# A change to a kernel

A Trainium2 kernel in raw Bass. Each change is traced through the code before it is run; then its result is given, and at the end why.

## The inputs

From the reference program:

~~~python
kernel_name = 'mk_seq_postln_d1_jaxref_r4_0086e5'
~~~

The reference program's inputs, by name, type and shape:

~~~text
L0_attn_q: float32 [1, 4096, 256]
L0_attn_in_proj_weight: float32 [768, 256]
L0_attn_in_proj_bias: float32 [768]
L0_attn_out_w: float32 [256, 256]
L0_attn_out_b: float32 [256]
L0_attn_rel_pe: float32 [129, 16]
L0_ffn_wqkv: float32 [2, 256, 1536]
L0_ffn_q_scale: float32 [2, 64]
L0_ffn_k_scale: float32 [2, 64]
L0_ffn_wo: float32 [2, 512, 256]
L0_ffn_ln_g: float32 [2, 256]
L0_ffn_ln_b: float32 [2, 256]
L0_ffn_w1: float32 [2, 256, 1364]
L0_ffn_b1: float32 [2, 1364]
L0_ffn_w2: float32 [2, 682, 256]
L0_ffn_b2: float32 [2, 256]
~~~

## The kernel

This version passes the check below. Parts that the changes do not touch are left out, as marked.

~~~python
from contextlib import ExitStack
import concourse.bass as bass
from concourse import mybir
F32 = mybir.dt.float32
BF16 = mybir.dt.bfloat16
ACT = mybir.ActivationFunctionType
ALU = mybir.AluOpType
AX = mybir.AxisListType
P = 128
N = 4096
E = 256
KE = E // P
TILES = N // P
LN_EPS = 1e-5
HEADS = 16
D = E // HEADS
CLIP = 64
GROUP = P // D
CH = 512
CHUNKS = N // CH
TPC = CH // P
Q_PARTS = (0, 0, 0, 1, 1, 2)
K_RUNS = (3, 2, 1)
TERMS = len(Q_PARTS)
ROWS = TERMS * D
MROWS = 2
VW = D + 1
WIN_TILES = TILES + TPC - 1
SLAB = 2 * P
PAD = CLIP
PAIRS = TILES // 2
QUADS = TILES // 4
BLOCK_U = SLAB // CHUNKS
BLOCK_W = BLOCK_U - 1 + P
UG = BLOCK_U // 2
def project_heads(nc, x_T, w_in_T, b_in, pe_edges, q_stack, k_parts, v_wide):
    with ExitStack() as ctx:
        sb = lambda name, shape, dt=F32: ctx.enter_context(nc.sbuf_tensor(name, shape, dt))
        sem = lambda name: ctx.enter_context(nc.semaphore(name))
# ... lines 40 to 44 left out
        bias = sb("unit_bias", [P, 6])
        x_in = sb("x_in", [P, 2, KE, CH])
# ... lines 47 to 69 left out
        block = ctx.enter_context(nc.Block())
# ... lines 71 to 132 left out
        def _(act):
# ... lines 134 to 138 left out
            with act.Fori(0, CHUNKS) as n:
# ... lines 140 to 154 left out
                ins.then_inc(v_staged, 1)
        @block.vector
        def _(dve):
# ... lines 158 to 162 left out
            for unit in range(2):
                for side in range(2):
                    ins = dve.tensor_tensor(bias[:, 2 + 2 * unit + side:3 + 2 * unit + side],
                                            qk_bias[:, 2 + unit:3 + unit], edges[:, 1 - side:2 - side],
                                            ALU.add)
            ins.then_inc(bias_made, 1)
            with dve.Fori(0, CHUNKS) as n:
                for v in range(6):
# ... lines 171 to 173 left out
                    dve.wait_ge(rest_done, n * 6 + v + 7)
                    dve.tensor_copy(part[:, 1, v, :], rest[:, v % 2, :]).then_inc(mid_done, 1)
# ... lines 176 to 183 stand in the diff
        sb = lambda name, shape, dt=F32: ctx.enter_context(nc.sbuf_tensor(name, shape, dt))
        ps = lambda name, shape, dt=F32: ctx.enter_context(nc.psum_tensor(name, shape, dt))
# ... lines 186 to 195 stand in the diff
        R_COLS = 3 * P - 1 - PAD
        L_COLS = 3 * P - 1 - 3 * PAD
        ext = sb("table_ext", [D, R_COLS + L_COLS])
        ext_rest = sb("table_rest", [D, R_COLS + L_COLS])
        ext_part = sb("table_part", [D, 3, R_COLS + L_COLS], BF16)
# ... lines 201 to 208 stand in the diff
        inv_sum = sb("inv_sum", [P, TPC, 1])
        scores = [ps(f"scores{i}", [P, 2, CH]) for i in range(2)]
        out_ps = ps("out_ps", [P, CH])
        max_ps = [ps(f"max_ps{i}", [P, CH]) for i in range(2)]
        small_ps = ps("small_ps", [P, CH])
# ... lines 214 to 216 left out
        table_ready = sem("table_ready")
        cleared = sem("cleared")
        ident_ready = sem("ident_ready")
# ... lines 220 to 227 stand in the diff
        max_ready = sem("max_ready")
        max_read = sem("max_read")
        max_step = sem("max_step")
        max_cut = sem("max_cut")
        max_rows = sem("max_rows")
        max_placed = sem("max_placed")
        scores_ready = sem("scores_ready")
        near_added = sem("near_added")
        exp_done = sem("exp_done")
        pv_done = sem("pv_done")
        out_copied = sem("out_copied")
        out_summed = sem("out_summed")
        norm_step = sem("norm_step")
        normed = sem("normed")
        block = ctx.enter_context(nc.Block())
        def place(n):
            return n // CHUNKS, n % CHUNKS
        @block.sync
        def _(sp):
            sp.dma_start(table_raw[:], rel_T).then_inc(consts_in, 16)
            sp.dma_start(ident_f[:], ident).then_inc(consts_in, 16)
            sp.dma_start(sum_sel[:], part_sum).then_inc(consts_in, 16)
            def load_keys(n, par, j):
                h, c = place(n)
                a, b, _ = PIECES[j]
                row = 0
                for run in K_RUNS:
                    rows = run * D
                    sp.dma_start(keys[par][row:row + rows, a * P:b * P],
                                 k_parts[bass.ds(h, 1), 0:rows, bass.ds(c * CH + a * P, (b - a) * P)]
                                 ).then_inc(keys_in[par][j], 16)
                    row += rows
            def load_queries(n, par):
# ... lines 261 to 277 stand in the diff
                for which in range(run):
                    sp.dma_start(ext_rows[row:row + D, :], ext_part[:, which, :]
                                 ).then_inc(table_rows_in, 16)
                    row += D
# ... lines 282 to 287 stand in the diff
                    load_queries(n + 2, par)
                    sp.wait_ge(pv_done, n * QUADS + QUADS + 2)
                    load_values(n + 2, par)
        @block.gpsimd
        def _(pool):
            for i in range(2):
# ... lines 294 to 330 stand in the diff
                        if a <= last_tile < b or (g == 0 and j == 0):
                            pe.wait_ge(keys_in[par][j], (n // 2) * 48 + 48)
                pe.wait_ge(max_read, n * MAX_GROUPS + k + 1)
# ... lines 334 to 340 stand in the diff
                    mm = pe.matmul(bank[:, pos * P:(pos + 1) * P], near_window[par][:, slab, u:u + P],
                                   ident_b[:], start=False, stop=i == len(near) - 1)
                mm.then_inc(max_ready, 1)
            def max_to_rows(n, par):
                pe.wait_ge(max_cut, n + 3)
                for t in range(TPC):
# ... lines 347 to 366 stand in the diff
                    pe.wait_ge(out_copied, n)
                pe.wait_ge(exp_done, n * PAIRS + 2 * q + 4)
                for i in range(4):
                    mm = pe.matmul(out_ps[32 * i:32 * i + VW, :], values[par][:, 4 * q + i, :],
# ... lines 371 to 384 stand in the diff
                for t in range(TPC):
# ... lines 386 to 446 stand in the diff
            act.sem_inc(exp_done, 2)
            def keep_bias(block_no, half):
                h, b = place(block_no)
                act.wait_ge(bias_ready, block_no * 2 + half + 1)
# ... lines 451 to 476 stand in the diff
            dve.sem_inc(max_cut, 2)
            dve.sem_inc(pv_done, 2)
            dve.memset(out_ps[:], 0.0).then_inc(ident_ready, 1)
            for i in range(2):
                dve.memset(keys[i][ROWS:ROWS + MROWS, :], 1.0).then_inc(ident_ready, 1)
            dve.wait_ge(consts_in, 48)
            dve.tensor_copy(ident_b[:], ident_f[:]).then_inc(ident_ready, 1)
            spans = ((0, PAD, 0, None), (PAD, 2 * CLIP - 1, 1, None), (PAD + 2 * CLIP - 1, P, 2 * CLIP, None),
                     (R_COLS, P, 0, None), (R_COLS + P, CLIP - 1, 1, None))
            for start, width, first, _ in spans:
                if first in (0, 2 * CLIP):
                    src = table_raw[:, first:first + 1].to_broadcast([D, width])
                else:
                    src = table_raw[:, first:first + width]
                ins = dve.tensor_copy(ext[:, start:start + width], src)
            ins.then_inc(max_step, 1)
# ... lines 493 to 507 left out
            for b in range(CHUNKS):
                if (b + 1) * BLOCK_U <= PAD + P:
                    first = P - 1 + PAD - b * BLOCK_U - (BLOCK_U - 1)
                else:
                    first = R_COLS + SLAB - 1 - b * BLOCK_U - (BLOCK_U - 1)
                ins = dve.tensor_copy(table[:, b, :], ext_rows[:, first:first + BLOCK_W])
            ins.then_inc(table_ready, 1)
            SETUP = 3
            def near_add(n, s):
                h, c = place(n)
                spans = {0: [(0, 0, 192, 1, 64), (1, 0, 320, 2, 0)],
                         1: [(0, 192, 448, 3, 0), (1, 320, 512, 4, 0)],
                         2: [(0, 448, 512, 5, 0)],
                         15: [(1, 0, 64, 0, 192)]}[s]
                if s == 0:
                    spans = [(0, 0, 192, 1, 64), (1, 64, 320, 2, 0)]
                dve.wait_ge(scores_ready, n * PAIRS + s + 1)
                for tile, a, b, slab, u in spans:
                    part = scores[s % 2][:, tile, a:b]
                    ins = dve.tensor_tensor(part, part,
# ... lines 528 to 583 stand in the diff
        a, b = stats[:, :, 1], stats[:, :, 4]
        dve.tensor_tensor(mean, a, b, ALU.add).then_inc(step, 1)
        dve.tensor_tensor(scratch, a, b, ALU.subtract).then_inc(step, 1)
        dve.wait_ge(step, first + 2)
        dve.tensor_scalar(mean, mean, 0.5, None, ALU.mult).then_inc(step, 1)
        dve.tensor_tensor(scratch, scratch, scratch, ALU.mult).then_inc(step, 1)
        dve.tensor_tensor(rstd, stats[:, :, 2], stats[:, :, 5], ALU.add).then_inc(step, 1)
        dve.wait_ge(step, first + 5)
        dve.tensor_scalar(scratch, scratch, 0.25, LN_EPS, ALU.mult, ALU.add).then_inc(step, 1)
        dve.wait_ge(step, first + 6)
        dve.scalar_tensor_tensor(out=rstd, in0=rstd, scalar=1.0 / E, in1=scratch, op0=ALU.mult,
                                 op1=ALU.add).then_inc(step, 1)
    if pool is not None:
# ... lines 597 to 603 stand in the diff
        weights = sb("out_weights", [P, KE, E])
        bias = sb("out_bias", [1, E])
        ones_row = sb("join_ones", [1, P])
# ... lines 607 to 612 stand in the diff
        joined = [ctx.enter_context(nc.psum_tensor(f"join_joined{i}", [P, CH], F32)) for i in range(2)]
        consts_in = sem("join_consts")
        ones_set = sem("join_ones_set")
        x_in = sem("join_x_in")
        picked = sem("picked")
# ... lines 618 to 620 left out
        summed = sem("summed")
        counted = sem("counted")
        step = sem("join_step")
        normed = sem("join_normed")
        copied = sem("join_copied")
        block = ctx.enter_context(nc.Block())
        @block.sync
        def _(sp):
# ... lines 629 to 635 stand in the diff
        @block.gpsimd
        def _(pool):
            pool.memset(expo[:], -0.5).then_inc(ones_set, 1)
            pool.sem_inc(tile_turned, 2)
            with pool.Fori(0, TILES // 2) as m:
# ... lines 641 to 647 stand in the diff
        def _(pe):
            pe.wait_ge(consts_in, 48)
            pe.wait_ge(ones_set, 2)
            with pe.Fori(0, TILES // 2) as m:
                for par in range(2):
                    t = m * 2 + par
                    pe.wait_ge(picked, t + 1)
# ... lines 655 to 660 left out
                    pe.wait_ge(summed, t + 1)
# ... lines 662 to 667 left out
        def _(act):
            act.preload_act_table(ACT.Exp)
            act.sem_inc(tile_kept, 2)
            with act.Fori(0, TILES // 2) as m:
                for par in range(2):
                    t = m * 2 + par
                    act.wait_ge(tile_turned, t + 3)
                    act.wait_ge(summed, t + 1)
                    act.activation(tile_T[:, par, :], turned[par][:, 0:E], ACT.Copy).then_inc(tile_kept, 1)
        @block.vector
        def _(dve):
            dve.memset(ones_row[:], 1.0).then_inc(ones_set, 1)
            dve.sem_inc(summed, 2)
            dve.wait_ge(x_in, 16)
            with dve.Fori(0, TILES // 2) as m:
                for par in range(2):
# ... lines 684 to 690 stand in the diff
            end = layernorm_params(dve, None, stats, mean[:], rstd[:], scratch[:], expo, step, 0)
            dve.wait_ge(step, end)
            normalise(dve, tokens, mean, rstd, normed)
def normalise(dve, tokens, mean, rstd, normed):
    with dve.Fori(0, TILES) as t:
        tile = tokens[:, bass.ds(t, 1), :]
        dve.tensor_scalar(tile, tile, mean[:, bass.ds(t, 1)], rstd[:, bass.ds(t, 1)],
                          ALU.subtract, ALU.mult).then_inc(normed, 1)
DEPTH = 2
LHEADS = 8
LD = 64
INNER = LHEADS * LD
KI = INNER // P
HID = 682
HT = -(-HID // P)
HTAIL = HID - (HT - 1) * P
# ... lines 707 to 714 stand in the diff
        sem = lambda name: ctx.enter_context(nc.semaphore(name))
        bank = [ctx.enter_context(nc.psum_tensor(f"bank{i}", [P, CH], F32)) for i in range(4, 8)]
        quad = ctx.enter_context(nc.psum_tensor("quad", [P, 4, CH], F32))
        wqkv = sb("wqkv", [P, KE, 3 * INNER])
        wo = sb("wo", [P, KI, E])
        w1 = sb("w1", [P, KE, 2 * HID])
        w2 = sb("w2", [P, HT, E])
        b2 = sb("b2", [1, E])
# ... lines 723 to 729 left out
        tile_in = [sb(f"win_tile{i}", [P, E]) for i in range(2)]
# ... lines 731 to 737 left out
        turn = sb("turn", [P, 4 * LD])
# ... lines 739 to 742 left out
        top = sb("top", [P, LHEADS])
# ... lines 744 to 774 left out
        block = ctx.enter_context(nc.Block())
# ... lines 776 to 1090 left out
        def _(dve):
# ... lines 1092 to 1170 left out
            def batch(b, g, more):
                for i in range(HT):
# ... lines 1173 to 1176 left out
                    dve.scalar_tensor_tensor(out=hidden[0:rows, i, :], in0=quad[0:rows, 2 * (i % 2), :],
                                             scalar=b1[0:rows, 0, i:i + 1], in1=gate[0:rows, i % 2, :],
                                             op0=ALU.add, op1=ALU.mult).then_inc(S.hidden_ready, 1)
# ... lines 1180 to 1185 left out
                ins.then_inc(S.batch_done, 1)
# ... lines 1187 to 1200 left out
            with dve.Fori(0, TILES) as t:
                tile = tokens[:, bass.ds(t, 1), :]
                dve.tensor_tensor(tile, tile, rot[:, bass.ds(t, 1), :], ALU.add).then_inc(S.end_added, 1)
                dve.wait_ge(S.end_added, t + 1)
                dve.bn_stats(end_stats[:, bass.ds(t, 1), :], tokens[:, bass.ds(t, 1), :]).then_inc(S.end_counted, 1)
# ... lines 1206 to 1209 left out
            normalise(dve, tokens, end_mean, end_rstd, S.end_normed)
def build(nc, ins, out):
    q_stack = nc.dram_tensor("q_stack", [HEADS, ROWS, N], BF16, kind="Internal").ap()
    k_parts = nc.dram_tensor("k_parts", [HEADS, 3 * D, 2 * N], BF16, kind="Internal").ap()
# ... lines 1214 to 1224 stand in the diff
    import numpy as np
    f = np.float32
    half = np.arange(0, LD, 2, dtype=f)
    inv_freq = f(1.0) / np.power(f(10000.0), half / f(LD), dtype=f)
    t = np.arange(N, dtype=f)
    freqs = t[:, None] * inv_freq[None, :]
    base = (half + f(0.4 * LD)) / f(1.4 * LD)
    power = (t - f(N // 2)) / f(P // 2)
# ... lines 1233 to 1240 left out
    part_sum = np.zeros((P, VW), f)
# ... lines 1242 to 1256 left out
        "pe_edges": np.tile(pe[::2 * CLIP], (1, GROUP)), "rel_T": pe.T,
# ... lines 1258 to 1264 left out
    ins, feed = {}, {}
# ... lines 1266 to 1268 left out
        ins[name] = nc.dram_tensor(f"in_{name}", a.shape, mybir.dt.from_np(a.dtype), kind="ExternalInput").ap()
# ... lines 1270 to 1273 left out
~~~

## The check

Each version is built for the chip and then run in the instruction-level simulator with its race detector on. The run must end, and the outputs must be finite and agree with the reference within bounds. A version can fail by a data race, a semaphore race, a deadlock, NaN or inf, wrong values, a read of memory that it has not written, or a refusal by the build. The simulator fills memory that was never written with NaN and refuses most reads of bytes that still belong to an earlier tile. The race detector takes semaphore waits and drains, with what follows from them, as order. Queue order serves between TensorE's matmuls and transposes, except in the row-tile case below; on another engine it does not order a compute instruction's write after an earlier compute instruction's read, whatever the distance. It also counts as data races, when nothing orders them, two engines on one PSUM bank and 32-partition quadrant, reads included; two matmuls from different row tiles of one tiling mode into one bank and quadrant; and two Pool instructions in which different Q7 cores both read or both write the same 16 partitions, the cores being counted from each operand's start partition. A wait on an engine's compute instruction covers its earlier compute instructions. Most reads of SBUF or PSUM bytes last written under another tensor's name are refused, padding included.

## Change 1, to the kernel above

~~~diff
--- before.py
+++ after.py
@@ -176,8 +176,11 @@
                     dve.wait_ge(mid_done, n * 6 + v + 1)
                     dve.tensor_tensor(part[:, 2, v, :], rest[:, v % 2, :], part[:, 1, v, :], ALU.subtract
                                       ).then_inc(low_done, 1)
+def same(pool, out, in_, ones):
+    return pool.tensor_tensor(out, in_, ones[:].to_broadcast(list(in_.shape)), ALU.mult)
 def attend(nc, q_stack, k_parts, v_wide, rel_T, ident, part_sum, attn):
     NEXT_GEN = CHUNKS + 1
+    LEAD = 12
     TOTAL = HEADS * CHUNKS
     MAX_GROUPS = TPC * (TILES // TPC)
     with ExitStack() as ctx:
@@ -186,10 +189,13 @@
         sem = lambda name: ctx.enter_context(nc.semaphore(name))
         keys = [sb(f"keys{i}", [ROWS + MROWS, WIN_TILES * P], BF16) for i in range(2)]
         queries = [sb(f"queries{i}", [ROWS + MROWS, CH], BF16) for i in range(2)]
+        max_queries = [sb(f"max_queries{i}", [ROWS, CH], BF16) for i in range(2)]
         values = [sb(f"values{i}", [P, TILES, VW]) for i in range(2)]
-        head_q = sb("head_q", [ROWS, PAD + N + PAD], BF16)
+        head_q = sb("head_q", [ROWS, 2, N + SLAB], BF16)
         near_bias = sb("near_bias", [P, 2, TILES + 2, SLAB])
         near_window = [sb(f"near_window{i}", [P, TPC + 2, SLAB + 2 * PAD], BF16) for i in range(2)]
+        block_q = [sb(f"block_q{i}", [ROWS, TILES, BLOCK_U], BF16) for i in range(2)]
+        block_table = [sb(f"block_table{i}", [ROWS, BLOCK_W], BF16) for i in range(2)]
         probs = [sb(f"probs{i}", [P, 2, CH]) for i in range(4)]
         table = sb("table", [ROWS, CHUNKS, BLOCK_W], BF16)
         table_raw = sb("table_raw", [D, 2 * CLIP + 1])
@@ -201,8 +207,10 @@
         ext_rows = sb("table_rows", [ROWS, R_COLS + L_COLS], BF16)
         ident_f = sb("ident_f", [P, P])
         ident_b = sb("ident_b", [P, P], BF16)
+        one_f = sb("one_f", [P, 1, 1])
+        one_b = sb("one_b", [ROWS, 1], BF16)
         sum_sel = sb("sum_sel", [P, VW])
-        group_max = sb("group_max", [P, MAX_GROUPS])
+        group_max = [sb(f"group_max{i}", [P, MAX_GROUPS]) for i in range(2)]
         row_max = sb("row_max", [P, TPC])
         max_parts = sb("max_parts", [P, TPC, MROWS], BF16)
         out_copy = sb("out_copy", [P, CH])
@@ -220,8 +228,10 @@
         PIECES = ((0, 8, 3), (8, 16, 7), (16, 24, 11), (24, WIN_TILES, 15))
         keys_in = [[sem(f"keys_in{i}_{j}") for j in range(4)] for i in range(2)]
         queries_in = [sem(f"queries_in{i}") for i in range(2)]
+        max_queries_in = [sem(f"max_queries_in{i}") for i in range(2)]
         values_in = [sem(f"values_in{i}") for i in range(2)]
-        head_q_in = sem("head_q_in")
+        head_q_in = [sem(f"head_q_in{i}") for i in range(2)]
+        block_ready = sem("block_ready")
         bias_ready = sem("bias_ready")
         bias_read = sem("bias_read")
         window_ready = sem("window_ready")
@@ -261,17 +271,20 @@
                 h, c = place(n)
                 sp.dma_start(queries[par][0:ROWS, :], q_stack[bass.ds(h, 1), :, bass.ds(c * CH, CH)]
                              ).then_inc(queries_in[par], 16)
+            def load_max_queries(n, par):
+                h, c = place(n)
+                sp.dma_start(max_queries[par][:], q_stack[bass.ds(h, 1), :, bass.ds(c * CH, CH)]
+                             ).then_inc(max_queries_in[par], 16)
             def load_values(n, par):
                 h, c = place(n)
                 sp.dma_start(values[par][:], v_wide[bass.ds(h, 1), :, bass.ds(c * (TPC * VW), TILES * VW)]
                              ).then_inc(values_in[par], 16)
             for par in range(2):
                 load_queries(par, par)
+                load_max_queries(par, par)
                 for j in range(4):
                     load_keys(par, par, j)
                 load_values(par, par)
-            for i in range(3):
-                pass
             sp.wait_ge(table_cut, 3)
             row = 0
             for run in K_RUNS:
@@ -282,6 +295,8 @@
             with sp.Fori(0, TOTAL // 2 - 1) as m:
                 for par in range(2):
                     n = m * 2 + par
+                    sp.wait_ge(max_ready, (n + 1) * MAX_GROUPS)
+                    load_max_queries(n + 2, par)
                     for j in range(4):
                         sp.wait_ge(scores_ready, n * PAIRS + PIECES[j][2] + 1)
                         load_keys(n + 2, par, j)
@@ -294,37 +309,64 @@
                 pool.memset(near_window[i][:], 0.0).then_inc(cleared, 1)
                 pool.memset(near_bias[:, i, 0, :], 0.0).then_inc(cleared, 1)
                 pool.memset(near_bias[:, i, TILES + 1, :], 0.0).then_inc(cleared, 1)
-            pool.memset(head_q[:, 0:PAD], 0.0).then_inc(cleared, 1)
-            pool.memset(head_q[:, PAD + N:], 0.0).then_inc(cleared, 1)
-            pool.wait_ge(cleared, 8)
-            def load_head_q(h):
-                pool.dma_start(head_q[:, PAD:PAD + N], q_stack[bass.ds(h, 1), :, :]).then_inc(head_q_in, 16)
-            def copy_window(h, c):
+            pool.memset(head_q[:, :, 0:PAD], 0.0).then_inc(cleared, 1)
+            pool.memset(head_q[:, :, PAD + N:], 0.0).then_inc(cleared, 1)
+            pool.memset(one_f[:], 1.0).then_inc(cleared, 1)
+            pool.memset(one_b[:], 1.0).then_inc(cleared, 1)
+            pool.wait_ge(cleared, 10)
+            def load_head_q(h, par):
+                pool.dma_start(head_q[:, par, PAD:PAD + N], q_stack[bass.ds(h, 1), :, :]
+                               ).then_inc(head_q_in[par], 16)
+            def copy_window(h, c, par):
                 n = h * CHUNKS + c
+                if c == 0:
+                    pool.wait_ge(bias_read, (h + 1) * (2 * CHUNKS))
                 pool.wait_ge(max_cut, n + 1)
-                ins = pool.tensor_copy(near_window[c % 2][:, :, PAD:PAD + SLAB],
-                                       near_bias[:, bass.ds(h % 2, 1), TPC * c:TPC * c + TPC + 2, :])
-                ins.then_inc(window_ready, 1)
-            load_head_q(0)
-            pool.wait_ge(bias_ready, 2 * CHUNKS)
-            load_head_q(1)
-            with pool.Fori(0, HEADS - 2) as h:
-                pool.wait_ge(bias_read, (h + 1) * (2 * CHUNKS))
-                for c in range(CHUNKS):
-                    copy_window(h, c)
-                pool.wait_ge(bias_ready, (h + 2) * (2 * CHUNKS))
-                load_head_q(h + 2)
-            with pool.Fori(HEADS - 2, HEADS) as h:
-                pool.wait_ge(bias_read, (h + 1) * (2 * CHUNKS))
-                for c in range(CHUNKS):
-                    copy_window(h, c)
+                same(pool, near_window[c % 2][:, :, PAD:PAD + SLAB],
+                     near_bias[:, par, TPC * c:TPC * c + TPC + 2, :], one_f).then_inc(window_ready, 1)
+            def copy_block(h, b, par):
+                e = h * CHUNKS + b
+                if b == 0:
+                    pool.wait_ge(head_q_in[par], h // 2 * 16 + 16)
+                if not isinstance(e, int) or e >= 2:
+                    pool.wait_ge(bias_ready, e * 2 - 2)
+                first = b * BLOCK_U
+                same(pool, block_table[b % 2][:], table[:, b, :], one_b)
+                src = head_q[:, par, first:first + N].rearrange("r (j u) -> r j u", u=P)
+                pool.tensor_copy(block_q[b % 2][:], src[:, :, 0:BLOCK_U]).then_inc(block_ready, 1)
+            pool.wait_ge(table_ready, 1)
+            for h in range(2):
+                load_head_q(h, h)
+            for b in range(CHUNKS):
+                copy_block(0, b, 0)
+            copy_block(1, 0, 1)
+            copy_window(0, 0, 0)
+            copy_window(0, 1, 0)
+            copy_block(1, 1, 1)
+            def during(h, c, par, block, window):
+                later = (c + 2) // CHUNKS
+                if window:
+                    copy_window(h + later, (c + 2) % CHUNKS, (par + later) % 2)
+                if block:
+                    copy_block(h + later + 1, (c + 2) % CHUNKS, (par + later + 1) % 2)
+            with pool.Fori(0, HEADS // 2 - 1) as m:
+                for par in range(2):
+                    h = m * 2 + par
+                    pool.wait_ge(block_ready, h * CHUNKS + CHUNKS)
+                    load_head_q(h + 2, par)
+                    for c in range(CHUNKS):
+                        during(h, c, par, True, True)
+            for c in range(CHUNKS):
+                during(HEADS - 2, c, 0, c < CHUNKS - 2, True)
+            for c in range(CHUNKS - 2):
+                during(HEADS - 1, c, 1, False, True)
         @block.tensor
         def _(pe):
             def max_group(n, par, k):
                 t, g = k % TPC, k // TPC
                 if k == 0:
                     pe.wait_ge(window_ready, n + 1)
-                    pe.wait_ge(queries_in[par], (n // 2) * 16 + 16)
+                    pe.wait_ge(max_queries_in[par], (n // 2) * 16 + 16)
                 if t == 0:
                     last_tile = TPC * g + 2 * TPC - 2
                     for j, (a, b, _) in enumerate(PIECES):
@@ -334,7 +376,7 @@
                 bank = max_ps[k % 2]
                 near = {0: [(0, t + 1, P), (1, t + 2, 0)],
                         TILES // TPC - 1: [(TPC - 1, t, 2 * P)]}.get(g, [])
-                mm = pe.matmul(bank[:], queries[par][0:ROWS, t * P:(t + 1) * P],
+                mm = pe.matmul(bank[:], max_queries[par][:, t * P:(t + 1) * P],
                                keys[par][0:ROWS, (t + TPC * g) * P:(t + TPC * (g + 1)) * P],
                                start=True, stop=not near)
                 for i, (pos, slab, u) in enumerate(near):
@@ -347,20 +389,22 @@
                     mm = pe.matmul(small_ps[ROWS:ROWS + MROWS, t * P:(t + 1) * P], max_parts[:, t, :],
                                    ident_b[:], start=True, stop=True)
                 mm.then_inc(max_rows, 1)
-            def score_pair(n, par, s):
-                if s == 0:
+            def score(n, par, c):
+                s = c // 2
+                if c == 0:
+                    pe.wait_ge(queries_in[par], (n // 2) * 16 + 16)
                     pe.wait_ge(max_placed, n + 1)
-                pe.wait_ge(exp_done, n * PAIRS + s + 1)
-                for i in range(2):
-                    c = 2 * s + i
-                    cut = min(c + 1, TPC) * P
-                    out = scores[s % 2][:, i, :]
-                    mm = pe.matmul(out[:, 0:cut], keys[par][:, c * P:(c + 1) * P],
-                                   queries[par][:, 0:cut], start=True, stop=True)
-                    if cut < CH:
-                        mm = pe.matmul(out[:, cut:CH], keys[par][:, (c + TILES) * P:(c + TILES + 1) * P],
-                                       queries[par][:, cut:CH], start=True, stop=True)
-                mm.then_inc(scores_ready, 1)
+                if c % 2 == 0:
+                    pe.wait_ge(exp_done, n * PAIRS + s + 1)
+                cut = min(c + 1, TPC) * P
+                out = scores[s % 2][:, c % 2, :]
+                mm = pe.matmul(out[:, 0:cut], keys[par][:, c * P:(c + 1) * P],
+                               queries[par][:, 0:cut], start=True, stop=True)
+                if cut < CH:
+                    mm = pe.matmul(out[:, cut:CH], keys[par][:, (c + TILES) * P:(c + TILES + 1) * P],
+                                   queries[par][:, cut:CH], start=True, stop=True)
+                if c % 2 == 1:
+                    mm.then_inc(scores_ready, 1)
             def pv_quad(n, par, q):
                 if q == 0:
                     pe.wait_ge(values_in[par], (n // 2) * 16 + 16)
@@ -371,14 +415,15 @@
                                    probs[(2 * q + i // 2) % 4][:, i % 2, :],
                                    start=q == 0, stop=q == QUADS - 1, skip_group_check=True)
                 mm.then_inc(pv_done, 1)
-            def make_bias(block_no, half):
-                h, b = place(block_no)
+            def make_bias(e, par, half):
+                if half == 0:
+                    pe.wait_ge(block_ready, e + 1)
+                pe.wait_ge(bias_read, e * 2 + half)
                 for i in range(UG):
                     u = half * UG + i
                     mm = pe.matmul(small_ps[:, i * TILES:(i + 1) * TILES],
-                                   table[:, bass.ds(b, 1), BLOCK_U - 1 - u:BLOCK_U - 1 - u + P],
-                                   head_q[:, bass.ds(b * BLOCK_U + u, TILES, P)],
-                                   start=True, stop=True)
+                                   block_table[par][:, BLOCK_U - 1 - u:BLOCK_U - 1 - u + P],
+                                   block_q[par][:, :, u], start=True, stop=True)
                 mm.then_inc(bias_ready, 1)
             def sum_quadrants(n, par):
                 pe.wait_ge(out_copied, n + 1)
@@ -386,61 +431,59 @@
                     mm = pe.matmul(small_ps[:, t * VW:(t + 1) * VW], out_copy[:, t * P:(t + 1) * P],
                                    sum_sel[:], start=True, stop=True)
                 mm.then_inc(out_summed, 1)
-            def chunk(n, par, bias, more):
-                groups = iter(range(MAX_GROUPS))
-                for s in range(2, PAIRS):
-                    score_pair(n, par, s)
-                    if more and s < 14:
-                        for _ in range(3 if s < 10 else 2):
-                            max_group(n + 1, 1 - par, next(groups))
-                    if bias and s in (4, 8):
-                        g = (n + NEXT_GEN) * 2 + s // 8
-                        if s == 4:
+            def max_slot(n, par, slot, ahead):
+                k = LEAD + slot
+                if k < MAX_GROUPS and ahead >= 1:
+                    max_group(n + 1, 1 - par, k)
+                if k >= MAX_GROUPS and ahead >= 2:
+                    max_group(n + 2, par, k - MAX_GROUPS)
+            def chunk(n, par, bias, ahead):
+                for turn in range(QUADS):
+                    nxt = turn >= QUADS - 2
+                    if turn == QUADS - 2 and ahead:
+                        if bias:
+                            pe.wait_ge(bias_read, (n + NEXT_GEN) * 2 + 2)
+                        else:
                             pe.wait_ge(normed, n)
-                            pe.wait_ge(head_q_in, ((n + NEXT_GEN) // CHUNKS) * 16 + 16)
-                        pe.wait_ge(bias_read, g)
-                        make_bias(n + NEXT_GEN, s // 8)
-                    if s % 2 == 1:
-                        pv_quad(n, par, (s - 3) // 2)
-                if more:
-                    if bias:
-                        pe.wait_ge(bias_read, (n + NEXT_GEN) * 2 + 2)
-                    else:
-                        pe.wait_ge(normed, n)
-                    max_to_rows(n + 1, 1 - par)
-                    for s in range(2):
-                        score_pair(n + 1, 1 - par, s)
-                pv_quad(n, par, QUADS - 1)
-                if more:
+                        max_to_rows(n + 1, 1 - par)
+                    pv_quad(n, par, turn)
+                    for i in range(4):
+                        max_slot(n, par, 4 * turn + i, ahead)
+                        for c in ((0, 1), (2,), (3,), ())[i]:
+                            if nxt and ahead:
+                                score(n + 1, 1 - par, 4 * (turn - QUADS + 2) + c)
+                            elif not nxt:
+                                score(n, par, 4 * (turn + 2) + c)
+                    if bias and turn < 2:
+                        if turn == 0:
+                            pe.wait_ge(normed, n)
+                        make_bias(n + NEXT_GEN, (par + NEXT_GEN) % 2, turn)
+                if ahead:
                     pe.wait_ge(max_placed, n + 2)
                 sum_quadrants(n, par)
             pe.wait_ge(consts_in, 48)
-            pe.wait_ge(table_ready, 1)
-            pe.wait_ge(cleared, 8)
+            pe.wait_ge(cleared, 10)
             pe.wait_ge(ident_ready, 4)
             for e in range(NEXT_GEN):
-                if e % CHUNKS == 0:
-                    pe.wait_ge(head_q_in, (e // CHUNKS) * 16 + 16)
                 for half in range(2):
-                    pe.wait_ge(bias_read, 2 * e + half)
-                    make_bias(e, half)
-            for k in range(MAX_GROUPS):
-                max_group(0, 0, k)
+                    make_bias(e, e % 2, half)
+            for k in range(MAX_GROUPS + LEAD):
+                max_group(k // MAX_GROUPS, k // MAX_GROUPS, k % MAX_GROUPS)
             pe.wait_ge(bias_read, 2 * NEXT_GEN)
             max_to_rows(0, 0)
-            for s in range(2):
-                score_pair(0, 0, s)
+            for c in range(8):
+                score(0, 0, c)
             last_bias = (TOTAL - NEXT_GEN) // 2
             with pe.Fori(0, last_bias) as m:
                 for par in range(2):
-                    chunk(m * 2 + par, par, True, True)
-            chunk(2 * last_bias, 0, True, True)
-            chunk(2 * last_bias + 1, 1, False, True)
+                    chunk(m * 2 + par, par, True, 2)
+            chunk(2 * last_bias, 0, True, 2)
+            chunk(2 * last_bias + 1, 1, False, 2)
             with pe.Fori(last_bias + 1, TOTAL // 2 - 1) as m:
                 for par in range(2):
-                    chunk(m * 2 + par, par, False, True)
-            chunk(TOTAL - 2, 0, False, True)
-            chunk(TOTAL - 1, 1, False, False)
+                    chunk(m * 2 + par, par, False, 2)
+            chunk(TOTAL - 2, 0, False, 1)
+            chunk(TOTAL - 1, 1, False, 0)
         @block.scalar
         def _(act):
             act.preload_act_table(ACT.Exp)
@@ -451,26 +494,50 @@
                 act.activation(near_bias[:, bass.ds(h % 2, 1), 1:TILES + 1, bass.ds(b * BLOCK_U + half * UG, UG)],
                                small_ps[:].rearrange("p (a u j) -> p a j u", a=1, u=UG), ACT.Copy
                                ).then_inc(bias_read, 1)
-            def chunk(n, bias):
-                for s in range(PAIRS):
-                    if s in (0, 1, 2, 15):
-                        act.wait_ge(near_added, n * 4 + {0: 1, 1: 2, 2: 3, 15: 4}[s])
-                    act.wait_ge(scores_ready, n * PAIRS + s + 1)
-                    act.wait_ge(pv_done, n * QUADS + s // 2 + 1)
-                    act.activation(probs[s % 4][:], scores[s % 2][:], ACT.Exp).then_inc(exp_done, 1)
-                    if bias and s in (4, 8):
-                        if s == 4:
+            def exp_pair(n, s):
+                if s in (0, 1, 2, PAIRS - 1):
+                    act.wait_ge(near_added, n * 4 + {0: 1, 1: 2, 2: 3, PAIRS - 1: 4}[s])
+                act.wait_ge(scores_ready, n * PAIRS + s + 1)
+                act.wait_ge(pv_done, n * QUADS + s // 2 + 1)
+                act.activation(probs[s % 4][:], scores[s % 2][:], ACT.Exp).then_inc(exp_done, 1)
+            def place_max(n, par):
+                act.wait_ge(max_rows, n + 1)
+                act.activation(queries[par][ROWS:ROWS + MROWS, :], small_ps[ROWS:ROWS + MROWS, :], ACT.Copy
+                               ).then_inc(max_placed, 1)
+            def chunk(n, par, bias, more):
+                for s in range(4, PAIRS):
+                    if s == PAIRS - 1 and more:
+                        place_max(n + 1, 1 - par)
+                    exp_pair(n, s)
+                    if bias and s in (5, 7):
+                        if s == 5:
                             act.wait_ge(window_ready, n + 1)
-                        keep_bias(n + NEXT_GEN, s // 8)
-            act.wait_ge(cleared, 8)
+                        keep_bias(n + NEXT_GEN, s // 7)
+                for s in range(4):
+                    if more:
+                        exp_pair(n + 1, s)
+                    if s == 1:
+                        act.wait_ge(pv_done, n * QUADS + QUADS + 2)
+                        act.wait_ge(out_summed, n)
+                        act.activation(out_copy[:], out_ps[:], ACT.Copy).then_inc(out_copied, 1)
+            act.wait_ge(cleared, 10)
             for e in range(NEXT_GEN):
                 for half in range(2):
                     keep_bias(e, half)
-            last_bias = TOTAL - NEXT_GEN
-            with act.Fori(0, last_bias) as n:
-                chunk(n, True)
-            with act.Fori(last_bias, TOTAL) as n:
-                chunk(n, False)
+            place_max(0, 0)
+            for s in range(4):
+                exp_pair(0, s)
+            last_bias = (TOTAL - NEXT_GEN) // 2
+            with act.Fori(0, last_bias) as m:
+                for par in range(2):
+                    chunk(m * 2 + par, par, True, True)
+            chunk(2 * last_bias, 0, True, True)
+            chunk(2 * last_bias + 1, 1, False, True)
+            with act.Fori(last_bias + 1, TOTAL // 2 - 1) as m:
+                for par in range(2):
+                    chunk(m * 2 + par, par, False, True)
+            chunk(TOTAL - 2, 0, False, True)
+            chunk(TOTAL - 1, 1, False, False)
         @block.vector
         def _(dve):
             dve.sem_inc(max_read, 2)
@@ -528,56 +595,61 @@
                                             near_bias[:, bass.ds(h % 2, 1), bass.ds(c * TPC + slab, 1), u:u + b - a],
                                             ALU.add)
                 ins.then_inc(near_added, 1)
-            def cut_max(n):
-                step = SETUP + n
+            def find_max(n, par):
                 dve.wait_ge(max_read, n * MAX_GROUPS + MAX_GROUPS + 2)
-                dve.tensor_reduce(row_max[:], group_max[:].rearrange("p (g t) -> p t g", t=TPC), AX.X,
+                dve.tensor_reduce(row_max[:], group_max[par][:].rearrange("p (g t) -> p t g", t=TPC), AX.X,
                                   ALU.max).then_inc(max_step, 1)
+            def cut_high(n, par):
                 dve.wait_ge(max_step, n * 2 + SETUP + 1)
+                dve.wait_ge(max_rows, n)
                 dve.tensor_scalar(max_parts[:, :, 0], row_max[:], -1.0, None, ALU.mult).then_inc(max_step, 1)
+            def cut_low(n, par):
                 dve.wait_ge(max_step, n * 2 + SETUP + 2)
                 dve.scalar_tensor_tensor(out=max_parts[:, :, 1], in0=row_max[:], scalar=-1.0,
                                          in1=max_parts[:, :, 0], op0=ALU.mult, op1=ALU.subtract
                                          ).then_inc(max_cut, 1)
-            def max_pass(n):
-                for k in range(MAX_GROUPS):
-                    dve.wait_ge(max_ready, n * MAX_GROUPS + k + 1)
-                    dve.tensor_reduce(group_max[:, k:k + 1], max_ps[k % 2][:], AX.X, ALU.max
-                                      ).then_inc(max_read, 1)
-                cut_max(n)
-            def place_max(n, par):
-                dve.wait_ge(max_rows, n + 1)
-                dve.tensor_copy(queries[par][ROWS:ROWS + MROWS, :], small_ps[ROWS:ROWS + MROWS, :]
-                                ).then_inc(max_placed, 1)
+            def bank_max(n, par, k):
+                dve.wait_ge(max_ready, n * MAX_GROUPS + k + 1)
+                dve.tensor_reduce(group_max[par][:, k:k + 1], max_ps[k % 2][:], AX.X, ALU.max
+                                  ).then_inc(max_read, 1)
             def finish(n):
                 h, c = place(n)
-                dve.wait_ge(pv_done, n * QUADS + QUADS + 2)
-                dve.tensor_copy(out_copy[:], out_ps[:]).then_inc(out_copied, 1)
                 dve.wait_ge(out_summed, n + 1)
                 summed = small_ps[:, 0:TPC * VW].rearrange("p (t e) -> p t e", e=VW)
                 dve.reciprocal(inv_sum[:], summed[:, :, D:VW]).then_inc(norm_step, 1)
                 dve.wait_ge(norm_step, n + 1)
                 dve.tensor_tensor(attn[:, bass.ds(c * TPC, TPC), bass.ds(h * D, D)], summed[:, :, 0:D],
                                   inv_sum[:].to_broadcast([P, TPC, D]), ALU.mult).then_inc(normed, 1)
-            def chunk(n, par, more):
-                near_add(n, 2)
-                if more:
-                    max_pass(n + 1)
-                near_add(n, 15)
-                if more:
-                    place_max(n + 1, 1 - par)
-                    near_add(n + 1, 0)
-                    near_add(n + 1, 1)
+            def chunk(n, par, ahead):
+                for slot in range(MAX_GROUPS):
+                    k = LEAD + slot
+                    if slot == 4 * (QUADS - 2) - 1:
+                        near_add(n, PAIRS - 1)
+                    if ahead:
+                        at = slot - 4 * (QUADS - 2)
+                        if at in (1, 3, 5):
+                            near_add(n + 1, at // 2)
+                    if k < MAX_GROUPS and ahead >= 1:
+                        bank_max(n + 1, 1 - par, k)
+                    if k >= MAX_GROUPS and ahead >= 2:
+                        bank_max(n + 2, par, k - MAX_GROUPS)
+                    if ahead >= 1 and MAX_GROUPS - 1 <= k <= MAX_GROUPS + 1:
+                        (find_max, cut_high, cut_low)[k - MAX_GROUPS + 1](n + 1, 1 - par)
                 finish(n)
-            max_pass(0)
-            place_max(0, 0)
-            near_add(0, 0)
-            near_add(0, 1)
+            for k in range(MAX_GROUPS):
+                bank_max(0, 0, k)
+            find_max(0, 0)
+            cut_high(0, 0)
+            cut_low(0, 0)
+            for k in range(LEAD):
+                bank_max(1, 1, k)
+            for s in range(3):
+                near_add(0, s)
             with dve.Fori(0, TOTAL // 2 - 1) as m:
                 for par in range(2):
-                    chunk(m * 2 + par, par, True)
-            chunk(TOTAL - 2, 0, True)
-            chunk(TOTAL - 1, 1, False)
+                    chunk(m * 2 + par, par, 2)
+            chunk(TOTAL - 2, 0, 1)
+            chunk(TOTAL - 1, 1, 0)
 def layernorm_params(dve, pool, stats, mean, rstd, scratch, expo, step, first):
     tiles = stats.shape[1]
     if dve is not None:
@@ -597,7 +669,7 @@
         pool.wait_ge(step, first + 7)
         pool.tensor_tensor(rstd, rstd, expo[:, 0:tiles], ALU.pow).then_inc(step, 1)
     return first + 8
-def join_heads(nc, x, w_out_T, b_out, ident, attn, tokens, first_norm):
+def join_heads(nc, x, w_out_T, b_out, ident, tokens, first_norm):
     with ExitStack() as ctx:
         sb = lambda name, shape, dt=F32: ctx.enter_context(nc.sbuf_tensor(name, shape, dt))
         sem = lambda name: ctx.enter_context(nc.semaphore(name))
@@ -607,6 +679,7 @@
         ident_f = sb("join_ident", [P, P])
         tile_in = sb("join_tile", [P, 2, E])
         tile_T = sb("join_tile_T", [P, 2, E])
+        x_rows = sb("x_rows", [P, TILES, E])
         stats = sb("join_stats", [P, TILES, 6])
         mean, rstd, scratch, expo = (sb(f"join_{n}", [P, TILES]) for n in ("mean", "rstd", "scratch", "expo"))
         turned = [ctx.enter_context(nc.psum_tensor(f"join_turned{i}", [P, CH], F32)) for i in range(2)]
@@ -629,7 +702,7 @@
             sp.dma_start(weights[:], w_out_T.rearrange("(k p) n -> p k n", p=P)).then_inc(consts_in, 16)
             sp.dma_start(bias[:], b_out.rearrange("(a n) -> a n", a=1)).then_inc(consts_in, 16)
             sp.dma_start(ident_f[:], ident).then_inc(consts_in, 16)
-            sp.dma_start(tokens[:], x.rearrange("(t p) e -> p t e", p=P)).then_inc(x_in, 16)
+            sp.dma_start(x_rows[:], x.rearrange("(t p) e -> p t e", p=P)).then_inc(x_in, 16)
             sp.wait_ge(normed, TILES)
             sp.dma_start(first_norm, tokens[:]).then_inc(copied, 16)
             sp.wait_ge(copied, 16)
@@ -641,7 +714,7 @@
                 for par in range(2):
                     t = m * 2 + par
                     pool.wait_ge(tile_turned, t + 1)
-                    pool.tensor_copy(tile_in[:, par, :], attn[:, bass.ds(t, 1), :]).then_inc(picked, 1)
+                    pool.tensor_copy(tile_in[:, par, :], tokens[:, bass.ds(t, 1), :]).then_inc(picked, 1)
             pool.wait_ge(ones_set, 2)
             layernorm_params(None, pool, stats, mean[:], rstd[:], scratch[:], expo, step, 0)
         @block.tensor
@@ -684,7 +757,8 @@
                     t = m * 2 + par
                     dve.wait_ge(tile_joined, t + 1)
                     tile = tokens[:, bass.ds(t, 1), :]
-                    dve.tensor_tensor(tile, joined[par][:, 0:E], tile, ALU.add).then_inc(summed, 1)
+                    dve.tensor_tensor(tile, joined[par][:, 0:E], x_rows[:, bass.ds(t, 1), :], ALU.add
+                                      ).then_inc(summed, 1)
                     dve.wait_ge(summed, t + 3)
                     dve.bn_stats(stats[:, bass.ds(t, 1), :], tile).then_inc(counted, 1)
             dve.wait_ge(counted, TILES)
@@ -707,8 +781,6 @@
 BATCH = 4
 BATCHES = TILES // BATCH
 QK_SCALE = 8.0
-def same(pool, out, in_, ones):
-    return pool.tensor_tensor(out, in_, ones[:].to_broadcast(list(in_.shape)), ALU.mult)
 def local_layers(nc, w_qkv, qk_rows, w_o, ln_gb, w_1, b_1, w_2, b_2, rotary, masks, ident, tokens, first_norm, out):
     with ExitStack() as ctx:
         sb = lambda name, shape, dt=F32: ctx.enter_context(nc.sbuf_tensor(name, shape, dt))
@@ -1214,11 +1286,10 @@
     v_wide = nc.dram_tensor("v_wide", [HEADS, P, 2 * TILES * VW], F32, kind="Internal").ap()
     first_norm = nc.dram_tensor("first_norm", [P, TILES, E], F32, kind="Internal").ap()
     with ExitStack() as ctx:
+        project_heads(nc, ins["x_T"], ins["w_in_T"], ins["b_in"], ins["pe_edges"], q_stack, k_parts, v_wide)
         tokens = ctx.enter_context(nc.sbuf_tensor("tokens", [P, TILES, E], F32))
-        project_heads(nc, ins["x_T"], ins["w_in_T"], ins["b_in"], ins["pe_edges"], q_stack, k_parts, v_wide)
-        with nc.sbuf_tensor("attn", [P, TILES, E], F32) as attn:
-            attend(nc, q_stack, k_parts, v_wide, ins["rel_T"], ins["ident"], ins["part_sum"], attn)
-            join_heads(nc, ins["x"], ins["w_out_T"], ins["b_out"], ins["ident"], attn, tokens, first_norm)
+        attend(nc, q_stack, k_parts, v_wide, ins["rel_T"], ins["ident"], ins["part_sum"], tokens)
+        join_heads(nc, ins["x"], ins["w_out_T"], ins["b_out"], ins["ident"], tokens, first_norm)
         local_layers(nc, ins["w_qkv"], ins["qk_rows"], ins["w_o"], ins["ln_gb"], ins["w_1"], ins["b_1"],
                      ins["w_2"], ins["b_2"], ins["rotary"], ins["masks"], ins["ident"], tokens, first_norm, out)
 def shape_constants():
~~~

### Trace

1. The diff in order.
- `same` moves up; `LEAD = 12` is new.
- Attend buffers: adds `max_queries`, `block_q`, `block_table`, `one_f`, `one_b`; doubles `head_q` and `group_max`. Semaphores `max_queries_in`, `head_q_in[2]`, `block_ready`.
- SP: `load_max_queries`, after `max_ready`.
- Pool: `cleared` reaches 10; new `copy_window`, `copy_block` and `during` schedule.
- PE: max groups run 12 ahead into chunk n+2; scores split by tile; `make_bias` reads the block copies.
- ACT: takes `place_max` and the `out_ps` copy; chunks run s = 4..15, then 0..3 of n+1.
- DVE: `bank_max` by slot, with the cuts and `near_add` interleaved.
- Join: `attn` becomes `tokens`; `x_rows` is new; `tokens` is allocated after `project_heads`.

2. Space. In attend, per partition: keys 17920, near_bias 69632, head_q 17408, probs 16384, near_window 9216, block_q 4096, block_table 636, values 4352, both query sets 4096, the table tensors about 11220, the rest about 3200, tokens 32768. That is near 191000 of about 212992. PSUM stays at 4+1+2+1 banks. Join holds `tokens` and `x_rows`, as much as `tokens` and `attn` before.

3. Pool start. Six memsets in the loop plus four make `cleared` 10, which Pool, PE and ACT all await. `same` on Pool multiplies SBUF operands starting at partition 0: `one_b` [96,1] against [96,159], `one_f` [128,1,1] against [128,6,256]. `copy_block` at b = 7 reads up to 224 + 31·128 + 31 = 4223, inside 4352; the pads 0..63 and 4160.. were set by memset.

4. Does `copy_block` overwrite a block PE still reads? It waits `bias_ready >= e*2-2`, so blocks up to e-2 are done, and the slot is e%2. PE waits `block_ready >= e+1`; that increment rides on the second Pool instruction, so it covers `block_table` too. `load_head_q(h+2, par)` waits `block_ready >= h*8+8`, after every read of head h. The order runs 0..9, then block cc+10 during chunk cc; the last is `during(14,5)`, block 127. Closed.

5. Windows. `copy_window` waits `max_cut >= n+1`; with 2 preset, that is the cut of chunk n-2, after its last max matmul on `near_window[c%2]`. At c = 0 it needs blocks through 8h+7 kept. PE needs window 8h at slot 20 of chunk 8h-2, whose own turns 0 and 1 make block n+9 = 8h+7 and whose ACT keeps it at s = 5 and 7. Pool reaches it in `during(h-1, 6)`. Nothing earlier on Pool depends on a later PE turn, so there is no cycle.

6. Is `near_bias` overwritten early? `keep_bias(n+9)` follows `window_ready >= n+1` and exp s = 5 of n. At n = 8h+7 it writes columns 0..31 of the half belonging to head h, while `near_add(n, 15)` still has to read columns 192..255: disjoint. Block b = 1 follows exp (n,15), which awaited that add. The adds for s = 0, 1, 2 were awaited by their exps. Closed.

7. Max pipeline. Initially 32 + 12 groups. Chunk n does (n+1, 12..31) in slots 0..19 and (n+2, 0..11) in slots 20..31, on both PE and DVE. `max_read` has 2 preset, so group g waits for the read of g-2, the same bank. `max_queries[par]` is reloaded after `max_ready >= (n+1)*32`. Key pieces 0 and 1 of n+2 are reloaded after scores s = 3 and 7 of n, and are used in slots 20 and 24; pieces 2 and 3 are used in chunk n+1.

8. Could the DVE scratch be hit by write-after-read, since DVE queue order does not help? `find_max(n+1)` rewrites `row_max` after awaiting `max_read` of a `bank_max` later than `cut_low(n)`. `bank_max(n+2)` rewrites `group_max[par]` after `cut_high(n)` awaited `max_step` from `find_max(n)`. `cut_high` waits `max_rows >= n` before touching `max_parts`. `inv_sum` is rewritten only after further DVE self-waits or, in chunk 127, after `near_added` → exp → PV → `out_summed`.

9. `small_ps` has three users; the Trainium skill's PSUM page makes even two readers on one bank and quadrant a collision. Chunk n: `normed >= n` at turn 0, then `make_bias`, `keep_bias`; `bias_read >= (n+9)*2+2`, then `max_to_rows(n+1)`; `place_max` on ACT; `max_placed >= n+2`, then `sum_quadrants(n)`; `finish(n)` on DVE. Without bias, `normed` is awaited at turn 6. Chunk 127 awaits neither, but exp (127,15) needs `near_added`, a DVE increment after `finish(126)`, and PV quad 7 needs that exp. Every pair is ordered.

10. Deadlock around turns 5 to 7. Score 31 is issued after slot 22; DVE's `near_add(n,15)` sits before bank slot 23. PE turn 6 needs `max_cut` from slot 21, already issued. ACT does exp 14, `place_max(n+1)`, exp 15; score (n+1,0) awaits `max_placed`, s = 1 awaits exp 15. `near_add(n+1,0)` before bank 25 needs scores 0,1, issued after slot 24; s = 1 at 27 needs score 3, after slot 26; s = 2 at 29 needs score 5, after slot 28. PV quad 7 needs only exp 15. Each wait looks backwards.

11. The output copy. ACT waits `pv_done >= n*8+10` (2 preset, all eight quads) and `out_summed >= n`, after exp (n+1,1). Exp (n+1,2) wants only quad 7 for `probs`. PE's next quad 0 waits `out_copied >= n+1`, and `sum_quadrants(n)` the same. ACT and PE do not meet on `out_ps`.

12. Ends: 128-9 = 119, so the bias loop covers n = 0..117, then 118 with bias (block 127), 119 without, 120..125, 126, 127 on PE and ACT. DVE passes `ahead` 2 through 125, then 1, 0, matching PE. SP loads up to chunk 127.

13. `place_max` writes `queries[1-par]` rows 96..97: `max_rows` follows PE's scores of n-1 there, and the query DMA touches only rows 0..95. ACT may read PSUM and write bf16 to SBUF; operands start at 96.

14. Join. Attend writes every element of `tokens` (16 heads × 8 chunks). Pool copies tile t before `picked`, and DVE rewrites that tile only after `tile_joined >= t+1`, which descends from it. `x_rows` is written by one DMA, awaited by `x_in >= 16`.

15. Nothing above ends in a failure. The riskiest access is `keep_bias(n+9)` writing `near_bias` while `near_add(n,15)` is outstanding; disjoint columns and `near_added` for the next block close it. `small_ps` under three engines is next, closed by `normed`, `bias_read` and `max_placed`. The forecast is a pass.

Verdict before the run: it passes the check (chance of passing: 84 in 100).

### Result

The version passed the check.

## Why change 1 passed

A near version was refused by the build:

~~~text
AssertionError: ran out of SBUF while allocating tensor table_ext (dt.float32[16, 510]); need 2040B, have 476B (base=228868, top=229344)
  line 1338, in kernel: build(nc, ins, out)
  line 1287, in build: attend(nc, q_stack, k_parts, v_wide, ins["rel_T"], ins["ident"], ins["part_sum"], attn)
  line 202, in attend: ext = sb("table_ext", [D, R_COLS + L_COLS])
  line 185, in <lambda>: sb = lambda name, shape, dt=F32: ctx.enter_context(nc.sbuf_tensor(name, shape, dt))
~~~

From that version to this one (the hunks that bear on the fault; 8 others are left out):

~~~diff
--- before.py
+++ after.py
@@ -665,5 +670,5 @@
         pool.tensor_tensor(rstd, rstd, expo[:, 0:tiles], ALU.pow).then_inc(step, 1)
     return first + 8
-def join_heads(nc, x, w_out_T, b_out, ident, attn, tokens, first_norm):
+def join_heads(nc, x, w_out_T, b_out, ident, tokens, first_norm):
     with ExitStack() as ctx:
         sb = lambda name, shape, dt=F32: ctx.enter_context(nc.sbuf_tensor(name, shape, dt))
@@ -675,4 +680,5 @@
         tile_in = sb("join_tile", [P, 2, E])
         tile_T = sb("join_tile_T", [P, 2, E])
+        x_rows = sb("x_rows", [P, TILES, E])
         stats = sb("join_stats", [P, TILES, 6])
         mean, rstd, scratch, expo = (sb(f"join_{n}", [P, TILES]) for n in ("mean", "rstd", "scratch", "expo"))
@@ -697,5 +703,5 @@
             sp.dma_start(bias[:], b_out.rearrange("(a n) -> a n", a=1)).then_inc(consts_in, 16)
             sp.dma_start(ident_f[:], ident).then_inc(consts_in, 16)
-            sp.dma_start(tokens[:], x.rearrange("(t p) e -> p t e", p=P)).then_inc(x_in, 16)
+            sp.dma_start(x_rows[:], x.rearrange("(t p) e -> p t e", p=P)).then_inc(x_in, 16)
             sp.wait_ge(normed, TILES)
             sp.dma_start(first_norm, tokens[:]).then_inc(copied, 16)
@@ -709,5 +715,5 @@
                     t = m * 2 + par
                     pool.wait_ge(tile_turned, t + 1)
-                    pool.tensor_copy(tile_in[:, par, :], attn[:, bass.ds(t, 1), :]).then_inc(picked, 1)
+                    pool.tensor_copy(tile_in[:, par, :], tokens[:, bass.ds(t, 1), :]).then_inc(picked, 1)
             pool.wait_ge(ones_set, 2)
             layernorm_params(None, pool, stats, mean[:], rstd[:], scratch[:], expo, step, 0)
@@ -752,5 +758,6 @@
                     dve.wait_ge(tile_joined, t + 1)
                     tile = tokens[:, bass.ds(t, 1), :]
-                    dve.tensor_tensor(tile, joined[par][:, 0:E], tile, ALU.add).then_inc(summed, 1)
+                    dve.tensor_tensor(tile, joined[par][:, 0:E], x_rows[:, bass.ds(t, 1), :], ALU.add
+                                      ).then_inc(summed, 1)
                     dve.wait_ge(summed, t + 3)
                     dve.bn_stats(stats[:, bass.ds(t, 1), :], tile).then_inc(counted, 1)
@@ -1282,9 +1287,8 @@
     first_norm = nc.dram_tensor("first_norm", [P, TILES, E], F32, kind="Internal").ap()
     with ExitStack() as ctx:
+        project_heads(nc, ins["x_T"], ins["w_in_T"], ins["b_in"], ins["pe_edges"], q_stack, k_parts, v_wide)
         tokens = ctx.enter_context(nc.sbuf_tensor("tokens", [P, TILES, E], F32))
-        project_heads(nc, ins["x_T"], ins["w_in_T"], ins["b_in"], ins["pe_edges"], q_stack, k_parts, v_wide)
-        with nc.sbuf_tensor("attn", [P, TILES, E], F32) as attn:
-            attend(nc, q_stack, k_parts, v_wide, ins["rel_T"], ins["ident"], ins["part_sum"], attn)
-            join_heads(nc, ins["x"], ins["w_out_T"], ins["b_out"], ins["ident"], attn, tokens, first_norm)
+        attend(nc, q_stack, k_parts, v_wide, ins["rel_T"], ins["ident"], ins["part_sum"], tokens)
+        join_heads(nc, ins["x"], ins["w_out_T"], ins["b_out"], ins["ident"], tokens, first_norm)
         local_layers(nc, ins["w_qkv"], ins["qk_rows"], ins["w_o"], ins["ln_gb"], ins["w_1"], ins["b_1"],
                      ins["w_2"], ins["b_2"], ins["rotary"], ins["masks"], ins["ident"], tokens, first_norm, out)
~~~

The tightest place is SBUF in `attend`. The deciding rule comes from the message: an allocation must fit between `base` and `top`.

This change adds 8960 B per partition to `head_q`, 4096 for `block_q`, 2048 for `max_queries`, 636 for `block_table` and 128 for `group_max`. The near version kept `tokens` and `attn` live together, each 32 × 256 × 4 = 32768 B, although `attend` only fills the second. At `table_ext`, the printed tensors came to 146800 B plus 65536 B. The message's `base=228868` leaves 16532 B more, most of it probably the 16 KiB DMA scratch of the Trainium skill's SBUF page. Only 476 B of the 2040 needed were left.

Passing `tokens` to `attend` as its output removes 32768 B, which puts that base at 196100. The printed tensors from there on take 11354 B, ending near 207454, below `top=229344`.

The input rows then need another home: `x_rows` is allocated in `join_heads`, after `attend` has released its buffers. DVE overwrites a `tokens` tile only after `dve.wait_ge(tile_joined, t + 1)`.

The kernel before the change also held both tensors; its smaller buffers, about 15868 B less, made that fit.

On a chip. No chip run of this version is shown, and a pass in the simulator leaves that open.

The trace in hindsight. The forecast was right. Step 2 decided it: its total, "near 191000", recounts to 190922 B, against 223690 B with `attn` still resident. Step 14 rested partly on left-out PE lines for the chain from `picked` to `tile_joined`. The pass settles, for the simulator only, the doubts about `small_ps`, `near_bias` and the slot order; the near version's build failure says nothing about them. The closing step ranked `near_bias` as the riskiest access, while the near run showed space to be the narrow place.

To carry over. When a change doubles buffers in one phase, add up every tensor live there, including those an outer scope holds for a later phase. If one of these is reused as the phase's output, check where its former contents now live and what orders the later overwrite.
